# A change to a kernel

A Trainium2 kernel in raw Bass. Each change is traced through the code before it is run; then its result is given, and at the end why.

## The inputs

The reference program's inputs, by name, type and shape:

~~~text
x: float32 [64, 32, 256]
itok_B_1_198: int32 [64]
itok_B_0_7: int32 [64]
itok_B_0_6: int32 [64]
itok_B_0_15: int32 [64]
L0_cond_weights: float32 [200, 32, 32]
L0_attn_Wq: float32 [2048, 256]
L0_attn_Wk: float32 [2048, 256]
L0_attn_Wv: float32 [2048, 256]
L0_attn_Wg: float32 [2048, 256]
L0_attn_Wo: float32 [256, 2048]
L0_attn_Ws1: float32 [16, 256]
L0_attn_Ws2: float32 [1024, 16]
L0_attn_bs2: float32 [1024]
L0_attn_g_norm_weight: float32 [128]
L0_cond2_Wg: float32 [256, 1024]
L0_cond2_Wu: float32 [256, 1024]
L0_cond2_Wd: float32 [1024, 256]
L0_cond2_Ag: float32 [8, 256, 16]
L0_cond2_Bg: float32 [8, 16, 1024]
L0_cond2_Au: float32 [8, 256, 16]
L0_cond2_Bu: float32 [8, 16, 1024]
L0_cond2_Ad: float32 [8, 1024, 16]
L0_cond2_Bd: float32 [8, 16, 256]
L0_ffn_w1: float32 [682, 256]
L0_ffn_w3: float32 [682, 256]
L0_ffn_w2: float32 [256, 682]
L1_cond_W: float32 [256, 256]
L1_cond_A: float32 [8, 16, 256]
L1_cond_Bm: float32 [8, 256, 16]
L1_cond_scalings: float32 [8]
L1_attn_W_qkv: float32 [256, 768]
L1_attn_b_qkv: float32 [768]
L1_attn_W_dense: float32 [256, 256]
L1_attn_b_dense: float32 [256]
L1_cond2_W: float32 [16, 256, 256]
L1_cond2_b: float32 [16, 256]
L1_ffn_w_gate_up: float32 [1408, 256]
L1_ffn_w_down: float32 [256, 704]
~~~

## The kernel

This version passes the check below. Parts that the changes do not touch are left out, as marked.

~~~python
from contextlib import ExitStack
import concourse.bass as bass
from concourse import mybir
from concourse.bass import ds
F32 = mybir.dt.float32
F32R = mybir.dt.float32r
BF16 = mybir.dt.bfloat16
I32 = mybir.dt.int32
ALU = mybir.AluOpType
ACT = mybir.ActivationFunctionType
AX = mybir.AxisListType
P = 128
B, T, D = 64, 32, 256
BPG = P // T
G = B // BPG
KD = D // P
# ... lines 17 to 31 left out
def attention0(nc, k, xres, x, cond, wcond, w_slices, wo, ws1, ws2b, gnorm, rope_cos, rope_sin, maskA, mask01):
    with ExitStack() as ctx:
        sb, psum, sem = k.tools(ctx)
        ident = k.ident
        NW = -(-wcond.shape[0] // P)
        TW = T * T
        PART = KD * 4 * QW // PARTS
# ... lines 39 to 42 left out
        w_hi = sb("w_hi", [P, 2, KD * 4 * QW], F32R)
        w_lo = sb("w_lo", [P, 2, KD * 4 * QW], F32R)
# ... lines 45 to 52 left out
        idx_i = sb("idx_i", [P, B], I32)
        idx_f = sb("idx_f", [P, NW, B])
        hot = sb("hot", [P, NW, B])
# ... lines 56 to 67 left out
        th = sb("th", [P, QW])
# ... lines 69 to 73 left out
        am = sb("am", [P, QW])
# ... lines 75 to 100 left out
        last = wcond.shape[0] - P
# ... lines 102 to 114 left out
        table_in, idx_in, idx_cast, idx_cut, hot_set = [sem(n) for n in "table_in idx_in idx_cast idx_cut hot_set".split()]
# ... lines 116 to 125 left out
        w_in = sem("w_in")
# ... lines 127 to 143 left out
        g_tanh, g_silu = sem("g_tanh"), sem("g_silu")
        y_mm, y_add = sem("y_mm"), sem("y_add")
# ... lines 146 to 180 left out
            def split(n):
                slot, cols = n // G % 2, ds(n % G * SLICE, SLICE)
                pool.wait_ge(w_first, n - G + PARTS + 1)
                pool.tensor_tensor(w_lo[:, slot, cols], w_raw[:, n % RING, :], w_hi[:, slot, cols].bitcast(F32),
                                   ALU.subtract).then_inc(w_second, 1)
# ... lines 186 to 201 left out
            def step(i, nxt, more):
                if nxt:
                    rotate_q(i + 1)
                pool.wait_ge(ok_exp, i + 1)
                pool.tensor_tensor(exz[:, :], ex[:, :], enz[:, :], ALU.mult).then_inc(p_z, 1)
                if nxt:
                    rotate_k(i + 1)
                if more:
                    split(i + LEAD)
                norm(i)
# ... lines 212 to 401 left out
            def split(n):
                slot, cols = n // G % 2, ds(n % G * SLICE, SLICE)
                act.activation(w_hi[:, slot, cols], w_raw[:, n % RING, :], ACT.Copy).then_inc(w_first, 1)
# ... lines 405 to 517 left out
            def y_out(i):
                dve.wait_ge(y_mm, i + 1)
                xr = xres[:, ds(i % G, 1), :].rearrange("p a d -> p (a d)")
                dve.tensor_tensor(xr, OE[:, 0:D], xr, ALU.add).then_inc(y_add, 1)
# ... lines 522 to 587 left out
def mlp0(nc, k, xres, raw, following, idx, wg, wu, wd, ag, au, ad, bg, bu, bd, w1, w3, w2):
    F = wg.shape[2]
    FC = F // P
    W = 512
    RG = W // P
    NS = B * T // W
    BS = W // T
    H = w1.shape[2]
    HC = -(-H // P)
    hw = [min(P, H - m * P) for m in range(HC)]
# ... lines 598 to 600 left out
        sb, psum, sem = k.tools(ctx)
        def split(name, shape):
            return sb(name + "_hi", shape, F32R), sb(name + "_lo", shape, F32R)
# ... lines 604 to 610 left out
        ones = sb("ones", [P, P])
        idx_i, idx_f = sb("idx2_i", [P, B], I32), sb("idx2_f", [P, B])
        hot = sb("hot2", [P, B])
        x_st = sb("x_st2", [P, RG, D])
        xT = split("xT2", [P, KD, W])
# ... lines 616 to 618 left out
        th = sb("th2", [P, 2, W])
# ... lines 620 to 623 left out
        bank = [psum(f"m{i}", [P, W]) for i in range(8)]
# ... lines 625 to 630 left out
        following_in, ad_mm, h_last, f_last, ug_mask = [
            sem("m0_" + n) for n in "following_in ad_mm h_last f_last ug_mask".split()]
        w_in = [sem(f"m0_w_in{n}") for n in range(6)]
# ... lines 634 to 690 left out
            def step(i, nxt=True):
                for m in range(FC - 1):
                    h_low(pool, i * FC + m + 1, m, slice(0, P), h_first, h_second)
                    if isinstance(i, int) and i == 0 and m == 0:
                        low(pool, len(pieces) - 1, w_late)
                if nxt:
                    u_low(i + 1)
                for m in range(HC - 2):
                    h_low(pool, i * HC + m + 1, m, slice(0, hw[m]), f_first, f_second)
# ... lines 700 to 820 left out
            def xT_out(i):
                act.wait_ge(xT_tr, i + 1)
                for c in range(KD):
                    m = act.activation(xT[0][:, c, :], bank[c][:, :], ACT.Copy)
                m.then_inc(xT_first, 1)
# ... lines 826 to 875 left out
            def x_out(i):
                dve.tensor_copy(x_st[:, :, :], xres[:, ds(i * RG, RG), :]).then_inc(x_copy, 1)
# ... lines 878 to 990 left out
def weights1(sb, raw, idx, wc, aa, bm, scal, wqkv, bqkv, wden, bden, cneg, rcos, rsin):
# ... lines 992 to 997 left out
    idx_i = sb("idx3_i", [P, B], I32)[:, :]
    to = [idx_i, take(KD, D), take(KD, P), take(D), take(1), take(KD, 3 * D), take(3 * D), take(KD, D), take(D, rows=1),
          take(T), take(4), take(4)]
    of = [idx.partition_broadcast(P), wc, aa, bm, scal, wqkv, bqkv.partition_broadcast(P), wden, bden.unsqueeze(0),
          cneg, rcos, rsin]
    return to, list(zip(to, of))
def attention1(nc, k, xres, here, last):
    idx_i, wc_s, aa_s, bm_s, scal_s, wqkv_s, bqkv_s, wden_s, bden_s, cneg_s, rcos_s, rsin_s = here
    HD, NH = 16, 16
    with ExitStack() as ctx:
        sb, psum, sem = k.tools(ctx)
        ones = sb("ones3", [1, P])
        idx_f, hot = sb("idx3_f", [P, B]), sb("hot3", [P, B])
        x_st, xT, am_, cT = sb("x_st3", [P, D]), sb("xT3", [P, KD, P]), sb("am3", [P, P]), sb("cT3", [P, KD, P])
        qk = sb("qk3", [P, 2 * NH, 32])
        r1, r2 = sb("r1", [P, 2 * NH, 4]), sb("r2", [P, 2 * NH, 4])
# ... lines 1014 to 1019 left out
        S = psum("S3", [P, 4, 512])
# ... lines 1021 to 1023 left out
        O = psum("O3", [P, 512])
        (following_in, ones_set, idx_cast, hot_set, x_copy, xT_tr, xT_ev, a_mm, a_mask, c_mm, cT_ev, qk_mm, v_mm, qk_add,
         v_add, r_cos, r_sin, r_sum, qT_tr, kT_tr, qT_ev, kT_ev, s_mm, s_cut, s_max, s_sub, s_exp, s_sum, s_rec, e_tr,
         o_mm, o_nrm, oT_tr, oT_ev, y_mm, y_add, pads) = [sem("a1_" + n) for n in (
# ... lines 1028 to 1036 stand in the diff
            return [t[:, ds(r, 1), :].rearrange("p a c -> p (a c)") if len(t.shape) == 3 else t[:, ds(r, 1)] for t in w], n
        block = ctx.enter_context(nc.Block())
        @block.sync
        def _(sp):
            for to, of in last.loads[:2]:
                sp.dma_start(to, of).then_inc(w_in, 16)
# ... lines 1043 to 1048 stand in the diff
            pool.memset(qk[:, :, :], 0.0).then_inc(pads, 1)
            def front(g):
                pool.wait_ge(qk_add, g + 1)
                rot = qk[:, :, 0:4]
                swapped = rot.rearrange("p h (s d) -> p h s d", s=2)[:, :, ::-1, :]
                cos = rcos_s[:, :].unsqueeze(1).to_broadcast([P, 2 * NH, 4])
                sin = rsin_s[:, :].rearrange("p (s d) -> p s d", s=2).unsqueeze(1).to_broadcast([P, 2 * NH, 2, 2])
                pool.tensor_tensor(r1[:, :, :], rot, cos, ALU.mult).then_inc(r_cos, 1)
                pool.tensor_tensor(r2[:, :, :].rearrange("p h (s d) -> p h s d", s=2), swapped, sin, ALU.mult).then_inc(r_sin, 1)
                pool.wait_ge(r_cos, g + 1)
                pool.wait_ge(r_sin, g + 1)
# ... lines 1060 to 1065 stand in the diff
            def turn_x(g):
                pe.wait_ge(x_copy, g + 1)
                pe.wait_ge(v_add, g)
                for c in range(KD):
                    m = pe.transpose(A[:, c * P:(c + 1) * P], x_st[:, c * P:(c + 1) * P], k.ident[:, :])
                m.then_inc(xT_tr, 1)
# ... lines 1072 to 1080 left out
            def condition(g):
                pe.wait_ge(a_mask, g + 1)
                for oc in range(KD):
                    cols = slice(oc * P, (oc + 1) * P)
# ... lines 1085 to 1098 left out
            def turn_qk(g, then=True):
                pe.wait_ge(r_sum, g + 1)
                for n, (bank, done) in enumerate(((QK, qT_tr), (KT, kT_tr))):
                    if n == 1:
                        pe.wait_ge(kT_ev, g)
                    for a in range(4):
# ... lines 1105 to 1108 left out
                        src = qk[:, n * NH + 4 * a:n * NH + 4 * a + 4, :].rearrange("p h d -> p (h d)")
                        m = pe.transpose(bank[:, a * P:(a + 1) * P], src, k.ident[:, :])
                    m.then_inc(done, 1)
            def score(a, r, b):
                rows, cols = slice(32 * r, 32 * r + HD), slice(b * T, (b + 1) * T)
# ... lines 1114 to 1177 left out
        def _(act):
            def x_out(g):
                act.activation(x_st[:, :], xres[:, ds(g, 1), :].rearrange("p a d -> p (a d)"), ACT.Copy).then_inc(x_copy, 1)
            def xT_out(g):
                act.wait_ge(xT_tr, g + 1)
                act.activation(xT[:, :, :].rearrange("p c r -> p (c r)"), A[:, 0:D], ACT.Copy).then_inc(xT_ev, 1)
            def c_out(g):
                act.wait_ge(c_mm, g + 1)
                act.activation(cT[:, :, :].rearrange("p c r -> p (c r)"), A[:, 0:D], ACT.Copy).then_inc(cT_ev, 1)
            def qk_out(g):
                for t_, bank, tr, ev in ((qT, QK, qT_tr, qT_ev), (kT, KT, kT_tr, kT_ev)):
                    act.wait_ge(tr, g + 1)
                    act.wait_ge(s_mm, g)
                    act.activation(t_[:, :, :].rearrange("p c r -> p (c r)"), bank[:, :], ACT.Copy).then_inc(ev, 1)
            def soft(g):
                act.wait_ge(s_sub, g + 1)
                act.activation(ex[:, :, :], sh[:, :, :], ACT.Exp, scale=HD ** -0.5).then_inc(s_exp, 1)
# ... lines 1195 to 1205 stand in the diff
                soft(g)
                if far:
                    xT_out(g + 2)
# ... lines 1209 to 1216 stand in the diff
            c_out(0)
            qk_out(0)
# ... lines 1219 to 1233 stand in the diff
            dve.wait_ge(pads, 1)
            dve.tensor_copy(idx_f[:, :], idx_i[:, :]).then_inc(idx_cast, 1)
            dve.wait_ge(idx_cast, 1)
            dve.tensor_scalar(hot[:, :], idx_f[:, :], k.pcol[:, 0:1], scal_s[:, 0:1], ALU.is_equal, ALU.mult).then_inc(hot_set, 1)
            dve.wait_ge(hot_set, 1)
# ... lines 1239 to 1250 left out
            def cut(g):
# ... lines 1252 to 1264 left out
            def total(g):
                dve.tensor_reduce(sm[:, :], ex[:, :, :], AX.X, ALU.add).then_inc(s_sum, 1)
                dve.wait_ge(s_sum, g + 1)
                dve.reciprocal(rs[:, :].rearrange("p (a b) -> p b a", b=4), sm[:, :].rearrange("p (b a) -> p b a", b=4)).then_inc(s_rec, 1)
            def o_out(g):
                dve.wait_ge(o_mm, g + 1)
                dve.wait_ge(s_rec, g + 1)
                dve.tensor_tensor(heads(o[:, :]), heads(O[:, 0:D]), rs[:, :].unsqueeze(2).to_broadcast([P, NH, HD]),
                                  ALU.mult).then_inc(o_nrm, 1)
            def y_out(g):
                dve.wait_ge(y_mm, g + 1)
# ... lines 1276 to 1282 stand in the diff
                dve.tensor_scalar(sc, am, 1.0 / QMAX, QEPS, ALU.mult, ALU.max).then_inc(wq_scale, 1)
# ... lines 1284 to 1294 stand in the diff
                cut(g)
                soft(g)
# ... lines 1297 to 1317 left out
            step(G - 1, nxt=False, far=False, prep=True)
            o_out(G - 1)
            y_out(G - 1)
# ... lines 1321 to 1626 stand in the diff
    with ExitStack() as whole:
        made = []
        def tools(ctx):
            def sb(name, shape, dt=F32):
                return ctx.enter_context(nc.sbuf_tensor(name, shape, dt))
            def psum(name, shape, dt=F32):
                return ctx.enter_context(nc.psum_tensor(name, shape, dt))
            def sem(name):
                made.append(nc.alloc_semaphore(name=name))
                return made[-1]
# ... lines 1637 to 1643 left out
        sb, _, sem = tools(whole)
        k.ident = sb("ident", [P, P])
        k.pcol = sb("pcol", [P, 1])
        k.prow = sb("prow", [P, 1])
        xres = sb("xres", [P, G, D])
        first = sem("first")
        with nc.Block() as block:
            @block.sync
            def _(sp):
                sp.dma_start(k.ident[:, :], a["identity"]).then_inc(first, 16)
                sp.dma_start(k.pcol[:, :], a["pcol"]).then_inc(first, 16)
                sp.dma_start(k.prow[:, :], a["prow"]).then_inc(first, 16)
                sp.wait_ge(first, 48)
# ... lines 1657 to 1659 left out
        here1, loads1 = weights1(sb, raw, *[a[n] for n in ATT1])
        mlp0(nc, k, xres, raw, loads1, *[a[n] for n in MLP0])
# ... lines 1662 to 1672 stand in the diff
        return a.reshape(a.shape[0] // n, n, a.shape[1]).transpose(1, 0, 2)
    def ranks(a):
        return rows(a.transpose(1, 0, 2).reshape(a.shape[1], P))
# ... lines 1676 to 1685 left out
    return {
# ... lines 1687 to 1697 left out
        "wc": rows(i["L1_cond_W"].T), "aa": rows(i["L1_cond_A"].reshape(P, D).T),
        "bm": i["L1_cond_Bm"].transpose(0, 2, 1).reshape(P, D), "scal": np.repeat(i["L1_cond_scalings"], 16).reshape(P, 1),
# ... lines 1700 to 1706 stand in the diff
    import numpy as np
    def rotary(width):
        inv = 1.0 / np.float32(10000.0) ** (np.arange(0, width, 2, dtype=np.float32) / width)
        angle = np.arange(T, dtype=np.float32)[:, None] * inv[None].astype(np.float32)
        c, s = np.cos(angle), np.sin(angle)
        return np.tile(np.concatenate([c, c], 1), (BPG, 1)), np.tile(np.concatenate([-s, s], 1), (BPG, 1))
    j, t = np.arange(P)[:, None], np.arange(P)[None]
    seen = ((j // T == t // T) & (j <= t)).astype(np.float32)
    cos0, sin0 = rotary(DK)
    cos1, sin1 = rotary(4)
# ... lines 1717 to 1722 stand in the diff
        "cneg": np.tile(later, (BPG, 1)), "rcos1": cos1, "rsin1": sin1,
    }
# ... lines 1725 to 1738 left out
~~~

## The check

Each version is built for the chip and then run in the instruction-level simulator with its race detector on. The run must end, and the outputs must be finite and agree with the reference within bounds. A version can fail by a data race, a semaphore race, a deadlock, NaN or inf, wrong values, a read of memory that it has not written, or a refusal by the build. The simulator fills memory that was never written with NaN and refuses most reads of bytes that still belong to an earlier tile. The race detector takes semaphore waits and drains, with what follows from them, as order. Queue order serves between TensorE's matmuls and transposes, except in the row-tile case below; on another engine it does not order a compute instruction's write after an earlier compute instruction's read, whatever the distance. It also counts as data races, when nothing orders them, two engines on one PSUM bank and 32-partition quadrant, reads included; two matmuls from different row tiles of one tiling mode into one bank and quadrant; and two Pool instructions in which different Q7 cores both read or both write the same 16 partitions, the cores being counted from each operand's start partition. A wait on an engine's compute instruction covers its earlier compute instructions. Most reads of SBUF or PSUM bytes last written under another tensor's name are refused, padding included.

## Change 1, to the kernel above

~~~diff
--- before.py
+++ after.py
@@ -1028,9 +1028,10 @@
             "following_in ones_set idx_cast hot_set x_copy xT_tr xT_ev a_mm a_mask c_mm cT_ev qk_mm v_mm qk_add "
             "v_add r_cos r_sin r_sum qT_tr kT_tr qT_ev kT_ev s_mm s_cut s_max s_sub s_exp s_sum s_rec e_tr "
             "o_mm o_nrm oT_tr oT_ev y_mm y_add pads").split()]
-        w_in, wq_abs, wq_scale, wq_rec, wq_mul, wq_clip, wq_rnd, wq_int = [sem("a1_" + n) for n in (
-            "w_in wq_abs wq_scale wq_rec wq_mul wq_clip wq_rnd wq_int").split()]
-        PREP = G - 2 - last.R1
+        w_in, wq_abs, wq_scale, wq_rec, wq_rnd, wq_int = [sem("a1_" + n) for n in (
+            "w_in wq_abs wq_scale wq_rec wq_rnd wq_int").split()]
+        PREP = G - last.R2 - last.R1
+        e_hot, e_bias, idx4_cast = sem("a1_e_hot"), sem("a1_e_bias"), sem("a1_idx4_cast")
         def chunk(g):
             n = g - PREP
             w, r = (last.w1, n) if not isinstance(g, int) or n < last.R1 else (last.w2, n - last.R1)
@@ -1043,6 +1044,9 @@
             for to, of in last.loads[2:]:
                 sp.dma_start(to, of).then_inc(following_in, 16)
             sp.wait_ge(following_in, 16 * (len(last.loads) - 2))
+            for g in range(last.AHEAD):
+                last.gather(sp, g, following_in)
+            sp.wait_ge(following_in, 16 * (len(last.loads) - 2 + last.AHEAD * BPG))
         @block.gpsimd
         def _(pool):
             pool.memset(ones[:, :], 1.0).then_inc(ones_set, 1)
@@ -1060,6 +1064,17 @@
                 pool.tensor_tensor(rot, r1[:, :, :], r2[:, :, :], ALU.add).then_inc(r_sum, 1)
             with pool.Fori(0, G) as g:
                 front(g)
+            pool.wait_ge(following_in, 16 * (len(last.loads) - 2))
+            pool.tensor_copy(last.idx_f[:, :], last.idx_i[:, :]).then_inc(idx4_cast, 1)
+            pool.wait_ge(idx4_cast, 1)
+            pool.tensor_scalar(last.hot[:, :], last.idx_f[:, :], last.slot[:, 0:1], None, ALU.is_equal).then_inc(e_hot, 1)
+            pool.tensor_copy(last.be_s[:, :], last.be_raw[:, :]).then_inc(e_bias, 1)
+            pool.wait_ge(e_hot, 1)
+            pool.tensor_copy(last.hot_t[:, :, :], last.hot[:, :].unsqueeze(2).to_broadcast([last.BR, B, T])).then_inc(e_hot, 1)
+            low = slice(last.LOW, last.BR)
+            pool.wait_ge(e_hot, 2)
+            pool.wait_ge(e_bias, 1)
+            pool.tensor_tensor(last.be_s[low, :], last.be_raw[low, :], last.be_s[low, :].bitcast(F32), ALU.subtract).then_inc(e_bias, 1)
         @block.tensor
         def _(pe):
             pe.wait_ge(ones_set, 1)
@@ -1195,11 +1210,7 @@
             def oT_out(g):
                 act.wait_ge(oT_tr, g + 1)
                 act.activation(oT[:, :, :].rearrange("p c r -> p (c r)"), O[:, 0:D], ACT.Copy).then_inc(oT_ev, 1)
-            def rounded(g):
-                (w, _, _, _, q), n = chunk(g)
-                act.wait_ge(wq_rnd, n + 1)
-                act.activation(q, w, ACT.Copy, bias=-RND).then_inc(wq_int, 1)
-            def step(g, prev=True, far=True, farther=True, prep=False):
+            def step(g, prev=True, far=True, farther=True):
                 c_out(g + 1)
                 if prev:
                     oT_out(g - 1)
@@ -1209,8 +1220,6 @@
                 qk_out(g + 1)
                 if farther:
                     x_out(g + 3)
-                if prep:
-                    rounded(g)
             x_out(0)
             xT_out(0)
             x_out(1)
@@ -1219,15 +1228,12 @@
             xT_out(1)
             x_out(2)
             step(0, prev=False)
-            with act.Fori(1, PREP) as g:
+            with act.Fori(1, G - 3) as g:
                 step(g)
-            with act.Fori(PREP, G - 3) as g:
-                step(g, prep=True)
-            step(G - 3, farther=False, prep=True)
-            step(G - 2, far=False, farther=False, prep=True)
+            step(G - 3, farther=False)
+            step(G - 2, far=False, farther=False)
             oT_out(G - 2)
             soft(G - 1)
-            rounded(G - 1)
             oT_out(G - 1)
         @block.vector
         def _(dve):
@@ -1276,7 +1282,7 @@
                 xr = xres[:, ds(g, 1), :].rearrange("p a d -> p (a d)")
                 dve.tensor_tensor(xr, O[:, 0:D], xr, ALU.add).then_inc(y_add, 1)
             def rounding(g):
-                (w, am, sc, rc, _), n = chunk(g)
+                (w, am, sc, rc), n = chunk(g)
                 dve.wait_ge(w_in, 32)
                 dve.tensor_reduce(am, w, AX.X, ALU.max, apply_absolute_value=True).then_inc(wq_abs, 1)
                 dve.wait_ge(wq_abs, n + 1)
@@ -1284,11 +1290,10 @@
                 dve.wait_ge(wq_scale, n + 1)
                 dve.reciprocal(rc, sc).then_inc(wq_rec, 1)
                 dve.wait_ge(wq_rec, n + 1)
-                dve.tensor_tensor(w, w, rc.to_broadcast([P, int(w.shape[1])]), ALU.mult).then_inc(wq_mul, 1)
-                dve.wait_ge(wq_mul, n + 1)
-                dve.tensor_scalar(w, w, QMAX, -QMAX, ALU.min, ALU.max).then_inc(wq_clip, 1)
-                dve.wait_ge(wq_clip, n + 1)
-                dve.tensor_scalar(w, w, RND, None, ALU.add).then_inc(wq_rnd, 1)
+                dve.tensor_scalar(w, w, rc, RND, ALU.mult, ALU.add).then_inc(wq_rnd, 1)
+                if not isinstance(g, int) or n < last.R1:
+                    dve.wait_ge(wq_rnd, n + 1)
+                    dve.tensor_scalar(w, w, -RND, sc, ALU.add, ALU.mult).then_inc(wq_int, 1)
             def step(g, prev=True, nxt=True, far=True, prep=False):
                 if prev:
                     o_out(g - 1)
@@ -1321,306 +1326,306 @@
 QMAX, QEPS = 127.0, 1e-8
 RND = 12582912.0
 class Last:
-    def __init__(self, sb, idx, we, be, w1, w2):
-        NE, self.R1, self.R2 = be.shape[0], w1.shape[0] // P, w2.shape[0] // P
-        I1 = w2.shape[1]
-        self.idx_i, self.be_s, self.we_s = sb("idx4_i", [NE, B], I32), sb("be_s", [NE, D]), sb("we_s", [P, NE, KD, D])
-        self.w1 = (sb("w1r", [P, self.R1, D]), sb("am1", [P, self.R1]), sb("sc1", [P, self.R1]), sb("rc1", [P, self.R1]),
-                   sb("w1q", [P, self.R1, D], BF16))
-        self.w2 = (sb("w2r", [P, self.R2, I1]), sb("am2", [P, self.R2]), sb("sc2", [P, self.R2]), sb("rc2", [P, self.R2]),
-                   sb("w2q", [P, self.R2, I1], BF16))
+    AHEAD = 8
+    def __init__(self, sb, idx, we, be, slot, w1, w2):
+        self.we, self.NE = we, we.shape[0]
+        self.BR, self.LOW = be.shape[0], 2 * self.NE
+        self.R1, self.R2, self.I1 = w1.shape[0] // P, w2.shape[0] // P, w2.shape[1]
+        self.idx_i, self.idx_f = sb("idx4_i", [self.BR, B], I32), sb("idx4_f", [self.BR, B])
+        self.slot, self.hot = sb("slot4", [self.BR, 1]), sb("hot4", [self.BR, B])
+        self.hot_t = sb("hot4_t", [self.BR, B, T], F32R)
+        self.be_raw, self.be_s = sb("be_raw", [self.BR, D]), sb("be_s", [self.BR, D], F32R)
+        self.ring = sb("we_ring", [P, self.AHEAD, BPG, KD, D])
+        self.w1 = (sb("w1r", [P, self.R1, D]), sb("am1", [P, self.R1]), sb("sc1", [P, self.R1]), sb("rc1", [P, self.R1]))
+        self.w2 = (sb("w2r", [P, self.R2, self.I1]), sb("am2", [P, self.R2]), sb("sc2", [P, self.R2]), sb("rc2", [P, self.R2]))
         self.loads = [(self.w1[0][:, :, :], w1.rearrange("(c p) d -> p c d", p=P)),
                       (self.w2[0][:, :, :], w2.rearrange("(c p) d -> p c d", p=P)),
-                      (self.idx_i[:, :], idx.partition_broadcast(NE)), (self.be_s[:, :], be), (self.we_s[:, :, :, :], we)]
-def mlp1(nc, k, xres, out, last, be, w1):
-    NE = be.shape[0]
-    I1 = w1.shape[0] // 2
-    R1 = w1.shape[0] // P
-    R2 = last.R2
+                      (self.idx_i[:, :], idx.partition_broadcast(self.BR)), (self.be_raw[:, :], be), (self.slot[:, :], slot)]
+    def gather(self, sp, g, done):
+        for b in range(BPG):
+            e = sp.value_load(self.idx_i[0:1, g * BPG + b:g * BPG + b + 1], min_val=0, max_val=self.NE - 1)
+            sp.dma_start(self.ring[:, g % self.AHEAD, b, :, :],
+                         self.we[ds(e, 1), :, :, :].rearrange("e p c d -> (e p) c d")).then_inc(done, 16)
+def mlp1(nc, k, xres, out, last):
+    I1, R1, R2, AHEAD = last.I1, last.R1, last.R2, last.AHEAD
     HC = -(-I1 // P)
     hw = [min(P, I1 - m * P) for m in range(HC)]
+    W1 = R1 * P
+    NB = -(-W1 // 512)
     with ExitStack() as ctx:
         sb, psum, sem = k.tools(ctx)
-        idx_i, be_s, we_s = last.idx_i, last.be_s, last.we_s
-        (_, _, sc1, _, w1q), (_, _, sc2, _, w2q) = last.w1, last.w2
-        w1qT, w2qT = sb("w1qT", [P, KD, R1 * P], BF16), sb("w2qT", [P, HC, D], BF16)
-        dg = sb("dg", [P, R1 + R2, P])
-        ones = sb("ones4", [P, P])
-        sw1, sw2 = sb("sw1", [P, R1 * P]), sb("sw2", [P, D])
-        idb = sb("idb", [P, P], BF16)
-        idx_f, hot = sb("idx4_f", [NE, B]), sb("hot4", [NE, B])
-        x_st, xTm = sb("x_st4", [P, D]), sb("xTm", [P, BPG, KD, P])
-        hot_st = sb("hot_st", [NE, BPG, T])
-        y_s = sb("y4", [P, 2, D])
-        yq = sb("yq", [P, D], BF16)
-        yqT = sb("yqT", [P, KD, P], BF16)
+        be_s, hot_t, ring = last.be_s, last.hot_t, last.ring
+        (w1r, _, _, _), (w2r, _, sc2, _) = last.w1, last.w2
+        w1_hi, w1_lo = sb("w1_hi", [P, KD, W1], F32R), sb("w1_lo", [P, KD, W1], F32R)
+        w2qT = sb("w2qT", [P, HC, D], BF16)
+        dg, ones, sw2 = sb("dg4", [P, R2, P]), sb("ones4", [P, P]), sb("sw2", [P, D])
+        xT = sb("xT4", [P, 2, KD, P])
+        ys, yqT = sb("y4", [P, 2, D]), sb("yqT", [P, 2, KD, P], F32R)
         row = sb("row4", [P, 4, 8])
-        gu = sb("gu", [P, R1 * P])
-        th, hh, hr = sb("th4", [P, I1]), sb("hh4", [P, I1]), sb("hr4", [P, I1])
-        hq, hqT = sb("hq4", [P, I1], BF16), sb("hqT4", [P, HC, P], BF16)
+        th, hh, hr = sb("th4", [P, I1]), sb("hh4", [P, I1]), sb("hr4", [P, 2, HC * P])
+        hqT = sb("hqT4", [P, 2, HC, P], BF16)
         xo = sb("xo4", [P, 2, D])
-        XT, Y, YT, GU, HT, DN = (psum("XT4", [P, 512]), psum("Y4", [P, 512]), psum("YT4", [P, 1024], BF16),
-                                 psum("GU4", [P, 1536]), psum("HT4", [P, 1024], BF16), psum("DN4", [P, 512]))
-        (wq_tr, dg_set, dg_mm, dg_ev, ones_set, z_set, idx_cast,
-         hot_set, hot_copy, x_copy, xT_tr, xT_ev, y_mm, y_ev, y_abs, y_sc, y_rec, y_clip, y_int, y_tr, yT_ev, gu_mm,
-         gu_ev, sxh, g_tanh, g_t, h_mul, h_abs, sxx, h_sc, h_sc2, h_rec, h_rs, h_rnd, h_clip, h_int, h_tr, hT_ev, d_mm, d_ev, x_add, st) = [
-            sem("m1_" + n) for n in (
-            "wq_tr dg_set dg_mm dg_ev ones_set z_set idx_cast "
-            "hot_set hot_copy x_copy xT_tr xT_ev y_mm y_ev y_abs y_sc y_rec y_clip y_int y_tr yT_ev gu_mm "
-            "gu_ev sxh g_tanh g_t h_mul h_abs sxx h_sc h_sc2 h_rec h_rs h_rnd h_clip h_int h_tr hT_ev d_mm d_ev x_add st").split()]
-        st2 = [st, sem("m1_st_odd")]
-        wq_ev = [sem("m1_wq_ev_even"), sem("m1_wq_ev_odd")]
-        turns = []
-        for c in range(KD):
-            for r0 in range(0, R1, 8):
-                r1 = min(r0 + 8, R1)
-                turns.append(([w1q[:, r, c * P:(c + 1) * P] for r in range(r0, r1)], P, w1qT[:, c, r0 * P:r1 * P]))
-        for r in range(R2):
-            turns.append(([w2q[:, r, m * P:(m + 1) * P] for m in range(HC - 1)], P, w2qT[:, 0:HC - 1, r * P:(r + 1) * P]))
-        turns.append(([w2q[:, r, (HC - 1) * P:I1] for r in range(R2)], hw[-1], w2qT[0:hw[-1], HC - 1, :]))
-        DG = 4
-        diags = [(n, min(n + DG, R1)) for n in range(0, R1, DG)] + [(R1, R1 + R2)]
-        def turned(n):
-            sources, w, to = turns[n]
-            of = [YT, HT][n % 2][0:w, 0:len(sources) * P]
-            return to, of.rearrange("p (m c) -> p m c", c=P) if len(to.shape) == 3 else of
+        XY, Y, GU, HT, DN = (psum("XY4", [P, 512]), psum("Y4", [P, 512]), psum("GU4", [P, NB * 512]), psum("HT4", [P, 1024]),
+                             psum("DN4", [P, 512]))
+        (pads, w_tr, w_hi, w_lo, w2_tr, w2_first, w2_second, dg_set, dg_mm, dg_ev, more_in, xT_tr, xT_ev, y_mm, y_abs, y_sc, y_rec, y_rnd,
+         y_sq, y_tr, yT_ev, gu_mm, g_tanh, h_gate, h_mul, h_abs, h_top, h_rec, h_fac, h_rnd, h_tr, hT_ev, d_mm, d_ev, x_add,
+         st) = [sem("m1_" + n) for n in (
+             "pads w_tr w_hi w_lo w2_tr w2_first w2_second dg_set dg_mm dg_ev more_in xT_tr xT_ev y_mm y_abs y_sc y_rec y_rnd "
+             "y_sq y_tr yT_ev gu_mm g_tanh h_gate h_mul h_abs h_top h_rec h_fac h_rnd h_tr hT_ev d_mm d_ev x_add "
+             "st").split()]
+        TURNED = [[(GU, 0)], [(HT, 0), (DN, 1024)]]
+        BANKS = [(n * 512, min((n + 1) * 512, W1)) for n in range(NB)]
+        def turned(c, a, b):
+            if c == 0:
+                return GU[:, a:b]
+            return HT[:, a:b] if b <= 1024 else DN[:, a - 1024:b - 1024]
+        def parts(a, b):
+            cut = min(max(I1, a), b)
+            return [(x, y, f) for x, y, f in ((a, cut, 0.5), (cut, b, 1.0)) if x < y]
         block = ctx.enter_context(nc.Block())
         @block.sync
         def _(sp):
-            def store(i, e):
-                sp.wait_ge(x_add, i * 2 + e + 1)
-                sp.dma_start(out[ds((i * 2 + e) * P, P), :], xo[:, e, :]).then_inc(st2[e], 16)
-            with sp.Fori(0, G // 2) as i:
-                store(i, 0)
-                store(i, 1)
-            for e in range(2):
-                sp.wait_ge(st2[e], 16 * (G // 2))
+            def store(g):
+                sp.wait_ge(x_add, g + 1)
+                sp.dma_start(out[g * P:(g + 1) * P, :], xres[:, g, :]).then_inc(st, 16)
+            for g in range(G - AHEAD):
+                sp.wait_ge(y_mm, g + 1)
+                last.gather(sp, g + AHEAD, more_in)
+                if g >= 4:
+                    store(g - 4)
+            for g in range(G - AHEAD - 4, G):
+                store(g)
+            sp.wait_ge(st, 16 * G)
         @block.gpsimd
         def _(pool):
-            pool.memset(ones[:, :], 1.0).then_inc(ones_set, 1)
-            pool.memset(xTm[:, :, :, :], 0.0).then_inc(z_set, 1)
-            pool.tensor_copy(idb[:, :], k.ident[:, :]).then_inc(ones_set, 1)
-            pool.wait_ge(hot_set, 1)
-            pool.tensor_copy(hot_st[:, :, :], hot[:, 0:BPG].unsqueeze(2).to_broadcast([NE, BPG, T])).then_inc(hot_copy, 1)
-            for n, (a, b) in enumerate(diags):
-                sc = sc1[:, a:b] if b <= R1 else sc2[:, a - R1:b - R1]
-                pool.tensor_tensor(dg[:, a:b, :], k.ident[:, :].unsqueeze(1).to_broadcast([P, b - a, P]),
-                                   sc.unsqueeze(2).to_broadcast([P, b - a, P]), ALU.mult).then_inc(dg_set, 1)
-            def stationary(g):
-                pool.wait_ge(y_mm, g)
-                pool.tensor_copy(hot_st[:, :, :], hot[:, ds(g * BPG, BPG)].unsqueeze(2).to_broadcast([NE, BPG, T])).then_inc(hot_copy, 1)
-            with pool.Fori(1, G) as g:
-                stationary(g)
+            pool.memset(hr[:, :, :], RND).then_inc(pads, 1)
+            pool.memset(w2qT[:, :, :], 0.0).then_inc(pads, 1)
+            pool.memset(ones[:, :], 1.0 / QMAX).then_inc(pads, 1)
+            for r in range(R2):
+                pool.tensor_scalar(dg[:, r, :], k.ident[:, :], sc2[:, r:r + 1], None, ALU.mult).then_inc(dg_set, 1)
+            def square(g):
+                pool.wait_ge(y_sc, g + 1)
+                s = row[:, g % 4, 1:2]
+                pool.tensor_tensor(row[:, g % 4, 3:4], s, s, ALU.mult).then_inc(y_sq, 1)
+            def add(g):
+                pool.wait_ge(d_ev, g + 1)
+                pool.tensor_tensor(xres[:, g, :], xres[:, g, :], xo[:, g % 2, :], ALU.add).then_inc(x_add, 1)
+            square(0)
+            square(1)
+            for g in range(G):
+                if g + 2 < G:
+                    square(g + 2)
+                if g >= 1:
+                    add(g - 1)
+            add(G - 1)
         @block.tensor
         def _(pe):
             def turn_x(g):
-                pe.wait_ge(x_copy, g + 1)
+                if g >= 1:
+                    pe.wait_ge(xT_ev, g)
                 for c in range(KD):
-                    m = pe.transpose(XT[:, c * P:(c + 1) * P], x_st[:, c * P:(c + 1) * P], k.ident[:, :])
+                    m = pe.transpose(XY[:, c * P:(c + 1) * P], xres[:, g, c * P:(c + 1) * P], k.ident[:, :])
                 m.then_inc(xT_tr, 1)
             def experts(g):
                 pe.wait_ge(xT_ev, g + 1)
-                pe.wait_ge(hot_copy, g + 1)
-                pe.wait_ge(y_ev, g)
-                pe.matmul(Y[:, 0:D], hot_st[:, :, :].rearrange("e b t -> e (b t)"), be_s[:, :], start=True, stop=False)
-                for b in range(BPG):
-                    e = pe.value_load(idx_i[0:1, ds(g * BPG + b, 1)], min_val=0, max_val=NE - 1)
+                if g >= AHEAD:
+                    pe.wait_ge(more_in, 16 * BPG * (g - AHEAD + 1))
+                if g >= 1:
+                    pe.wait_ge(y_rnd, g)
+                hot = hot_t[:, g * BPG:(g + 1) * BPG, :].rearrange("e b t -> e (b t)")
+                pe.matmul(Y[:, 0:D], hot, be_s[:, :], start=True, stop=False)
+                for c in range(KD):
+                    for b in range(BPG):
+                        rows = slice(b * T, (b + 1) * T)
+                        m = pe.matmul(Y[rows, 0:D], xT[:, g % 2, c, rows], ring[:, g % AHEAD, b, c, :], start=False,
+                                      stop=(c == KD - 1), tile_position=(0, b * T))
+                m.then_inc(y_mm, 1)
+            def turn_y(g):
+                pe.wait_ge(y_rnd, g + 1)
+                if g >= 1:
+                    pe.wait_ge(yT_ev, g)
+                for c in range(KD):
+                    m = pe.transpose(XY[:, D + c * P:D + (c + 1) * P], ys[:, g % 2, c * P:(c + 1) * P], k.ident[:, :])
+                m.then_inc(y_tr, 1)
+            def gate_up(g):
+                pe.wait_ge(yT_ev, g + 1)
+                for n, (a, b) in enumerate(BANKS):
+                    if g >= 1 and n < 2:
+                        pe.wait_ge((h_gate, h_mul)[n], g)
                     for c in range(KD):
-                        m = pe.matmul(Y[:, 0:D], xTm[:, b, c, :], we_s[:, ds(e, 1), c, :], start=False,
-                                      stop=(b == BPG - 1 and c == KD - 1))
-                m.then_inc(y_mm, 1)
-            def gate_up(g):
-                pe.wait_ge(y_int, g + 1)
-                for c in range(KD):
-                    m = pe.transpose(YT[:, c * P:(c + 1) * P], yq[:, c * P:(c + 1) * P], idb[:, :])
-                m.then_inc(y_tr, 1)
-                pe.wait_ge(yT_ev, g + 1)
-                pe.wait_ge(gu_ev, g)
-                for n in range(0, R1 * P, 512):
-                    cols = slice(n, min(n + 512, R1 * P))
-                    for c in range(KD):
-                        m = pe.matmul(GU[:, cols], yqT[:, c, :], w1qT[:, c, cols], start=(c == 0), stop=(c == KD - 1))
-                m.then_inc(gu_mm, 1)
+                        pe.matmul(GU[:, a:b], yqT[:, g % 2, c, :], w1_hi[:, c, a:b], start=(c == 0), stop=False)
+                        m = pe.matmul(GU[:, a:b], yqT[:, g % 2, c, :], w1_lo[:, c, a:b], start=False, stop=(c == KD - 1))
+                    m.then_inc(gu_mm, 1)
             def turn_h(g):
-                pe.wait_ge(h_int, g + 1)
+                pe.wait_ge(h_rnd, g + 1)
+                if g >= 1:
+                    pe.wait_ge(hT_ev, g)
                 for m in range(HC):
-                    q = pe.transpose(HT[0:hw[m], m * P:(m + 1) * P], hq[:, m * P:m * P + hw[m]], idb[:, :])
+                    q = pe.transpose(HT[:, m * P:(m + 1) * P], hr[:, g % 2, m * P:(m + 1) * P], k.ident[:, :])
                 q.then_inc(h_tr, 1)
             def down(g):
                 pe.wait_ge(hT_ev, g + 1)
-                pe.wait_ge(d_ev, g)
+                if g >= 1:
+                    pe.wait_ge(d_ev, g)
                 for m in range(HC):
-                    q = pe.matmul(DN[:, 0:D], hqT[0:hw[m], m, :], w2qT[0:hw[m], m, :], start=(m == 0), stop=(m == HC - 1))
+                    q = pe.matmul(DN[:, 0:D], hqT[:, g % 2, m, :], w2qT[:, m, :], start=(m == 0), stop=(m == HC - 1))
                 q.then_inc(d_mm, 1)
-            def step(g, front=True, back=True, x=True):
-                if front:
+            def turn_w1(c):
+                for a, b in BANKS:
+                    for r in range(a // P, b // P):
+                        m = pe.transpose(turned(c, r * P, (r + 1) * P), w1r[:, r, c * P:(c + 1) * P], k.ident[:, :])
+                    m.then_inc(w_tr, 1)
+            def turn_w2(r):
+                pe.wait_ge(w_lo, (NB, 2 * NB)[r])
+                for m in range(HC):
+                    q = pe.transpose([GU, HT][r][0:hw[m], m * P:(m + 1) * P], w2r[:, r, m * P:m * P + hw[m]], k.ident[:, :])
+                q.then_inc(w2_tr, 1)
+            turn_x(0)
+            turn_w1(0)
+            turn_x(1)
+            turn_w1(1)
+            experts(0)
+            turn_x(2)
+            turn_w2(0)
+            turn_w2(1)
+            pe.wait_ge(pads, 3)
+            pe.wait_ge(dg_set, R2)
+            pe.matmul(DN[:, 0:D], ones[:, :], dg[:, :, :].rearrange("p n c -> p (n c)"), start=True, stop=True).then_inc(dg_mm, 1)
+            experts(1)
+            turn_y(0)
+            pe.wait_ge(w2_first, 1)
+            for g in range(G):
+                gate_up(g)
+                if g >= 1:
+                    turn_h(g - 1)
+                else:
+                    pe.wait_ge(w2_second, 1)
+                    pe.wait_ge(dg_ev, 1)
+                if g + 1 < G:
+                    turn_y(g + 1)
+                if g + 3 < G:
+                    turn_x(g + 3)
+                if g + 2 < G:
                     experts(g + 2)
-                if back:
-                    turn_h(g)
-                if x:
-                    turn_x(g + 3)
-                if back:
-                    down(g)
-                if front:
-                    gate_up(g + 2)
-            turn_x(0)
-            experts(0)
-            turn_x(1)
-            pe.wait_ge(ones_set, 2)
-            for n, (sources, w, _) in enumerate(turns):
-                if n >= 2:
-                    pe.wait_ge(wq_ev[n % 2], n // 2)
-                for j, src in enumerate(sources):
-                    m = pe.transpose([YT, HT][n % 2][0:w, j * P:(j + 1) * P], src, idb[:, :])
-                m.then_inc(wq_tr, 1)
-                if 1 <= n <= len(diags):
-                    a, b = diags[n - 1]
-                    pe.wait_ge(dg_set, n)
-                    to = GU[:, a * P:b * P] if b <= R1 else DN[:, 0:D]
-                    pe.matmul(to, ones[:, :], dg[:, a:b, :].rearrange("p n c -> p (n c)"),
-                              start=True, stop=True).then_inc(dg_mm, 1)
-            pe.wait_ge(dg_ev, 1)
-            pe.wait_ge(wq_ev[0], (len(turns) + 1) // 2)
-            pe.wait_ge(wq_ev[1], len(turns) // 2)
-            gate_up(0)
-            step(-1, back=False)
-            step(0)
-            with pe.Fori(1, G - 3) as g:
-                step(g)
-            step(G - 3, x=False)
-            step(G - 2, front=False, x=False)
-            step(G - 1, front=False, x=False)
+                if g >= 1:
+                    down(g - 1)
+            turn_h(G - 1)
+            down(G - 1)
         @block.scalar
         def _(act):
-            def x_out(g):
-                act.activation(x_st[:, :], xres[:, ds(g, 1), :].rearrange("p a d -> p (a d)"), ACT.Copy).then_inc(x_copy, 1)
             def xT_out(g):
                 act.wait_ge(xT_tr, g + 1)
-                act.wait_ge(y_mm, g)
-                for b in range(BPG):
-                    cols = slice(b * T, (b + 1) * T)
-                    m = act.activation(xTm[:, b, :, cols], XT[:, 0:D].rearrange("p (c r) -> p c r", c=KD)[:, :, cols], ACT.Copy)
-                m.then_inc(xT_ev, 1)
-            def y_out(g):
-                act.wait_ge(y_clip, g + 1)
-                act.activation(yq[:, :], y_s[:, g % 2, :], ACT.Copy, bias=-RND).then_inc(y_int, 1)
+                if g >= 2:
+                    act.wait_ge(y_mm, g - 1)
+                act.activation(xT[:, g % 2, :, :].rearrange("p c r -> p (c r)"), XY[:, 0:D], ACT.Copy).then_inc(xT_ev, 1)
+            def yT_out(g):
                 act.wait_ge(y_tr, g + 1)
-                act.activation(yqT[:, :, :].rearrange("p c r -> p (c r)"), YT[:, 0:D], ACT.Copy).then_inc(yT_ev, 1)
+                act.activation(yqT[:, g % 2, :, :].rearrange("p c r -> p (c r)"), XY[:, D:2 * D], ACT.Copy,
+                               bias=-RND).then_inc(yT_ev, 1)
             def gate(g):
-                act.wait_ge(gu_ev, g + 1)
-                act.wait_ge(sxh, g + 1)
-                act.activation(th[:, :], gu[:, 0:I1], ACT.Tanh, scale=row[:, g % 4, 3:4]).then_inc(g_tanh, 1)
-            def h_out(g):
-                act.wait_ge(h_clip, g + 1)
-                act.activation(hq[:, :], hr[:, :], ACT.Copy, bias=-RND).then_inc(h_int, 1)
+                for n in range(2):
+                    a, b = n * 512, min((n + 1) * 512, I1)
+                    act.wait_ge(gu_mm, NB * g + n + 1)
+                    act.activation(th[:, a:b], GU[:, a:b], ACT.Tanh, scale=row[:, g % 4, 1:2]).then_inc(g_tanh, 1)
+            def hT_out(g):
                 act.wait_ge(h_tr, g + 1)
-                act.activation(hqT[:, 0:HC - 1, :].rearrange("p c r -> p (c r)"), HT[:, 0:(HC - 1) * P], ACT.Copy)
-                act.activation(hqT[0:hw[-1], HC - 1, :], HT[0:hw[-1], (HC - 1) * P:HC * P], ACT.Copy).then_inc(hT_ev, 1)
-            def step(g, front=True, mid=True, back=True, x=True, far=True):
-                if back:
-                    h_out(g)
-                if x:
+                act.activation(hqT[:, g % 2, :, :].rearrange("p c r -> p (c r)"), HT[:, 0:HC * P], ACT.Copy,
+                               bias=-RND).then_inc(hT_ev, 1)
+            def w1_high(c):
+                for n, (a, b) in enumerate(BANKS):
+                    act.wait_ge(w_tr, c * NB + n + 1)
+                    for x, y, f in parts(a, b):
+                        m = act.activation(w1_hi[:, c, x:y], turned(c, x, y), ACT.Copy, scale=f)
+                    m.then_inc(w_hi, 1)
+            xT_out(0)
+            w1_high(0)
+            xT_out(1)
+            w1_high(1)
+            xT_out(2)
+            act.wait_ge(w2_tr, 1)
+            act.wait_ge(pads, 2)
+            act.activation(w2qT[:, 0:HC - 1, 0:P], GU[:, 0:(HC - 1) * P].rearrange("p (m c) -> p m c", c=P), ACT.Copy, bias=-RND)
+            act.activation(w2qT[0:hw[-1], HC - 1, 0:P], GU[0:hw[-1], (HC - 1) * P:HC * P], ACT.Copy, bias=-RND).then_inc(w2_first, 1)
+            yT_out(0)
+            for g in range(G):
+                gate(g)
+                if g >= 1:
+                    hT_out(g - 1)
+                if g + 1 < G:
+                    yT_out(g + 1)
+                if g + 3 < G:
                     xT_out(g + 3)
-                if far:
-                    x_out(g + 4)
-                if front:
-                    y_out(g + 2)
-                if mid:
-                    gate(g + 1)
-            x_out(0)
-            act.wait_ge(z_set, 1)
-            xT_out(0)
-            x_out(1)
-            for n in range(0, len(turns), 2):
-                act.wait_ge(wq_tr, n + 1)
-                act.activation(*turned(n), ACT.Copy).then_inc(wq_ev[0], 1)
-            xT_out(1)
-            x_out(2)
-            y_out(0)
-            step(-1, back=False)
-            with act.Fori(0, G - 4) as g:
-                step(g)
-            step(G - 4, far=False)
-            step(G - 3, x=False, far=False)
-            step(G - 2, front=False, x=False, far=False)
-            step(G - 1, front=False, mid=False, x=False, far=False)
+            hT_out(G - 1)
         @block.vector
         def _(dve):
-            dve.tensor_copy(idx_f[:, :], idx_i[:, :]).then_inc(idx_cast, 1)
-            dve.wait_ge(idx_cast, 1)
-            dve.tensor_scalar(hot[:, :], idx_f[:, :], k.prow[0:NE, 0:1], None, ALU.is_equal).then_inc(hot_set, 1)
+            def w1_low(c):
+                for n, (a, b) in enumerate(BANKS):
+                    dve.wait_ge(w_hi, c * NB + n + 1)
+                    for x, y, f in parts(a, b):
+                        m = dve.scalar_tensor_tensor(out=w1_lo[:, c, x:y], in0=turned(c, x, y), scalar=f,
+                                                     in1=w1_hi[:, c, x:y].bitcast(F32), op0=ALU.mult, op1=ALU.subtract)
+                    m.then_inc(w_lo, 1)
             def front(g):
                 r = row[:, g % 4, :]
-                ys = y_s[:, g % 2, :]
                 dve.wait_ge(y_mm, g + 1)
                 dve.tensor_reduce(r[:, 0:1], Y[:, 0:D], AX.X, ALU.max, apply_absolute_value=True).then_inc(y_abs, 1)
                 dve.wait_ge(y_abs, g + 1)
                 dve.tensor_scalar(r[:, 1:2], r[:, 0:1], 1.0 / QMAX, QEPS, ALU.mult, ALU.max).then_inc(y_sc, 1)
                 dve.wait_ge(y_sc, g + 1)
                 dve.reciprocal(r[:, 2:3], r[:, 1:2]).then_inc(y_rec, 1)
-                dve.tensor_scalar(r[:, 3:4], r[:, 1:2], 0.5, None, ALU.mult).then_inc(sxh, 1)
                 dve.wait_ge(y_rec, g + 1)
-                dve.tensor_scalar(ys, Y[:, 0:D], r[:, 2:3], QMAX, ALU.mult, ALU.min).then_inc(y_ev, 1)
-                dve.wait_ge(y_ev, g + 1)
-                dve.tensor_scalar(ys, ys, -QMAX, RND, ALU.max, ALU.add).then_inc(y_clip, 1)
-                dve.wait_ge(sxh, g + 1)
-                dve.tensor_tensor(r[:, 4:5], r[:, 3:4], r[:, 1:2], ALU.mult).then_inc(sxx, 1)
-            def mid(g):
-                dve.wait_ge(gu_mm, g + 1)
-                dve.tensor_tensor(gu[:, :], GU[:, 0:R1 * P], sw1[:, :], ALU.mult).then_inc(gu_ev, 1)
-            def hid(g):
-                r = row[:, g % 4, :]
-                dve.wait_ge(g_tanh, g + 1)
-                dve.scalar_tensor_tensor(out=hh[:, :], in0=th[:, :], scalar=1.0, in1=gu[:, 0:I1], op0=ALU.add, op1=ALU.mult).then_inc(g_t, 1)
-                dve.wait_ge(g_t, g + 1)
-                dve.tensor_tensor(hr[:, :], hh[:, :], gu[:, I1:2 * I1], ALU.mult).then_inc(h_mul, 1)
+                if g >= 2:
+                    dve.wait_ge(y_tr, g - 1)
+                dve.tensor_scalar(ys[:, g % 2, :], Y[:, 0:D], r[:, 2:3], RND, ALU.mult, ALU.add).then_inc(y_rnd, 1)
+            def hidden(g):
+                dve.wait_ge(g_tanh, 2 * g + 2)
+                dve.scalar_tensor_tensor(out=hh[:, :], in0=th[:, :], scalar=1.0, in1=GU[:, 0:I1], op0=ALU.add,
+                                         op1=ALU.mult).then_inc(h_gate, 1)
+                dve.wait_ge(h_gate, g + 1)
+                dve.wait_ge(gu_mm, NB * g + NB)
+                if g >= 2:
+                    dve.wait_ge(h_tr, g - 1)
+                dve.tensor_tensor(hr[:, g % 2, 0:I1], hh[:, :], GU[:, I1:2 * I1], ALU.mult).then_inc(h_mul, 1)
+            def quantise(g):
+                r, h = row[:, g % 4, :], hr[:, g % 2, 0:I1]
                 dve.wait_ge(h_mul, g + 1)
-                dve.tensor_reduce(r[:, 5:6], hr[:, :], AX.X, ALU.max, apply_absolute_value=True).then_inc(h_abs, 1)
+                dve.tensor_reduce(r[:, 4:5], h, AX.X, ALU.max, apply_absolute_value=True).then_inc(h_abs, 1)
                 dve.wait_ge(h_abs, g + 1)
-                dve.wait_ge(sxx, g + 1)
-                dve.tensor_tensor(r[:, 6:7], r[:, 5:6], r[:, 4:5], ALU.mult).then_inc(h_sc, 1)
-                dve.wait_ge(h_sc, g + 1)
-                dve.tensor_scalar(r[:, 6:7], r[:, 6:7], 1.0 / QMAX, QEPS, ALU.mult, ALU.max).then_inc(h_sc2, 1)
-                dve.wait_ge(h_sc2, g + 1)
-                dve.reciprocal(r[:, 7:8], r[:, 6:7]).then_inc(h_rec, 1)
+                dve.wait_ge(y_sq, g + 1)
+                dve.tensor_scalar(r[:, 5:6], r[:, 4:5], r[:, 3:4], QMAX * QEPS, ALU.mult, ALU.max).then_inc(h_top, 1)
+                dve.wait_ge(h_top, g + 1)
+                dve.reciprocal(r[:, 6:7], r[:, 5:6]).then_inc(h_rec, 1)
                 dve.wait_ge(h_rec, g + 1)
-                dve.tensor_tensor(r[:, 7:8], r[:, 7:8], r[:, 4:5], ALU.mult).then_inc(h_rs, 1)
-                dve.wait_ge(h_rs, g + 1)
-                dve.tensor_scalar(hr[:, :], hr[:, :], r[:, 7:8], QMAX, ALU.mult, ALU.min).then_inc(h_rnd, 1)
-                dve.wait_ge(h_rnd, g + 1)
-                dve.tensor_scalar(hr[:, :], hr[:, :], -QMAX, RND, ALU.max, ALU.add).then_inc(h_clip, 1)
-            def back(g, e, i):
+                dve.tensor_scalar(r[:, 7:8], r[:, 6:7], r[:, 3:4], QMAX, ALU.mult, ALU.mult).then_inc(h_fac, 1)
+                dve.wait_ge(h_fac, g + 1)
+                dve.tensor_scalar(h, h, r[:, 7:8], RND, ALU.mult, ALU.add).then_inc(h_rnd, 1)
+            def back(g):
                 dve.wait_ge(d_mm, g + 1)
-                dve.wait_ge(st2[e], 16 * i)
-                dve.scalar_tensor_tensor(out=xo[:, e, :], in0=DN[:, 0:D], scalar=row[:, g % 4, 6:7], in1=sw2[:, :],
+                if g >= 2:
+                    dve.wait_ge(x_add, g - 1)
+                dve.scalar_tensor_tensor(out=xo[:, g % 2, :], in0=DN[:, 0:D], scalar=row[:, g % 4, 5:6], in1=sw2[:, :],
                                          op0=ALU.mult, op1=ALU.mult).then_inc(d_ev, 1)
-                dve.wait_ge(d_ev, g + 1)
-                xr = xres[:, ds(g, 1), :].rearrange("p a d -> p (a d)")
-                dve.tensor_tensor(xo[:, e, :], xo[:, e, :], xr, ALU.add).then_inc(x_add, 1)
-            def step(g, e=0, i=0, ahead=True, mid_=True, behind=True):
-                if ahead:
+            dve.wait_ge(pads, 1)
+            w1_low(0)
+            w1_low(1)
+            front(0)
+            dve.wait_ge(w2_tr, 2)
+            dve.wait_ge(pads, 2)
+            dve.tensor_scalar(w2qT[:, 0:HC - 1, P:D], HT[:, 0:(HC - 1) * P].rearrange("p (m c) -> p m c", c=P), -RND, None, ALU.add)
+            dve.tensor_scalar(w2qT[0:hw[-1], HC - 1, P:D], HT[0:hw[-1], (HC - 1) * P:HC * P], -RND, None, ALU.add).then_inc(w2_second, 1)
+            dve.wait_ge(dg_mm, 1)
+            dve.tensor_copy(sw2[:, :], DN[:, 0:D]).then_inc(dg_ev, 1)
+            front(1)
+            for g in range(G):
+                if g >= 1:
+                    quantise(g - 1)
+                hidden(g)
+                if g + 2 < G:
                     front(g + 2)
-                if mid_:
-                    mid(g + 1)
-                if behind:
-                    back(g, e, i)
-                if mid_:
-                    hid(g + 1)
-            front(0)
-            for n in range(1, len(turns), 2):
-                dve.wait_ge(wq_tr, n + 1)
-                dve.tensor_copy(*turned(n)).then_inc(wq_ev[1], 1)
-            dve.wait_ge(dg_mm, len(diags))
-            dve.tensor_copy(sw1[:, :], GU[:, 0:R1 * P])
-            dve.tensor_copy(sw2[:, :], DN[:, 0:D]).then_inc(dg_ev, 1)
-            step(-1, behind=False)
-            step(0, 0, 0)
-            step(1, 1, 0)
-            with dve.Fori(1, G // 2 - 1) as i:
-                step(i * 2, 0, i)
-                step(i * 2 + 1, 1, i)
-            step(G - 2, 0, G // 2 - 1, ahead=False)
-            step(G - 1, 1, G // 2 - 1, ahead=False, mid_=False)
+                if g >= 1:
+                    back(g - 1)
+            quantise(G - 1)
+            back(G - 1)
 class Kit:
     pass
 def build(nc, a, out):
@@ -1662,11 +1667,11 @@
         last = Last(sb, *[a[n] for n in MLP1])
         attention1(nc, k, xres, here1, last)
         renew()
-        mlp1(nc, k, xres, out, last, a["be"], a["w1i"])
+        mlp1(nc, k, xres, out, last)
 ATT0 = "x cond wcond w_slices wo ws1 ws2b gnorm rope_cos rope_sin mask_scale mask01".split()
 MLP0 = "ada0 wg wu wd ag au ad bg bu bd w1 w3 w2".split()
 ATT1 = "ada1 wc aa bm scal wqkv1 bqkv1 wden bden cneg rcos1 rsin1".split()
-MLP1 = "expert we be w1i w2i".split()
+MLP1 = "expert we be slot w1i w2i".split()
 def layout(i):
     import numpy as np
     def rows(a, n=P):
@@ -1700,7 +1705,7 @@
         "wqkv1": rows(i["L1_attn_W_qkv"][:, by_part]), "bqkv1": i["L1_attn_b_qkv"][by_part],
         "wden": rows(i["L1_attn_W_dense"]), "bden": i["L1_attn_b_dense"],
         "expert": i["itok_B_0_15"],
-        "we": i["L1_cond2_W"].reshape(-1, KD, P, D).transpose(2, 0, 1, 3), "be": i["L1_cond2_b"],
+        "we": i["L1_cond2_W"].reshape(-1, KD, P, D).transpose(0, 2, 1, 3), "be": np.concatenate([i["L1_cond2_b"]] * 3),
         "w1i": i["L1_ffn_w_gate_up"], "w2i": i["L1_ffn_w_down"],
     }
 def constants():
@@ -1717,6 +1722,7 @@
     later = np.where(np.arange(T)[None] > np.arange(T)[:, None], np.float32(-1e30), np.float32(0))
     return {
         "identity": np.eye(P, dtype=np.float32),
+        "slot": np.where(np.arange(3 * 16) // 16 == 1, -1, np.arange(3 * 16) % 16).astype(np.float32).reshape(3 * 16, 1),
         "pcol": (np.arange(P) // 16).astype(np.float32).reshape(P, 1), "prow": np.arange(P, dtype=np.float32).reshape(P, 1),
         "rope_cos": np.tile(cos0, (1, HQ)), "rope_sin": np.tile(sin0, (1, HQ)),
         "mask_scale": np.tile(seen * np.float32(DK ** -0.5), (1, HQ)), "mask01": np.tile(seen, (1, HQ)),
~~~

### Trace

1. Hunks in order.
 - a1 semaphores: wq_mul and wq_clip go; `PREP = G - last.R2 - last.R1`; e_hot, e_bias and idx4_cast are new.
 - SP in attention1: 8 gathers of BPG=4 DMAs each into `ring`, on following_in.
 - Pool in attention1: builds idx_f, hot, hot_t, be_s.
 - Act in attention1: `rounded` and its loop split go.
 - DVE `rounding`: fewer operations; w1 is dequantised in place, w2 keeps +RND.
 - Last: ring, hot_t, slot, be_raw; bf16 copies go.
 - mlp1: rewritten and unrolled; PSUM XY, Y, GU, HT, DN; SP refills the ring and stores from xres.
 - Layout and constants: `we` transposed, `be` tripled, `slot` added.

2. PREP. G=16 and R2=D/P=2, so G-R2-R1 equals the old G-2-R1. `chunk` returns one entry per tuple member; the tuples now have four, and `(w, am, sc, rc), n` unpacks four. The closing line is `self.w1 = (..., sb("rc1", ...))`.

3. Rounding. `tensor_scalar(w, w, rc, RND, mult, add)` follows the wq_rec wait. The second operation follows `wait_ge(wq_rnd, n + 1)`. For int g with n >= R1 it is skipped, so w2 stays at RND+q; the mlp1 evacuations of w2 subtract RND. Dropping the clip leaves |q| at 127 after rounding, since sc >= am/127. Values are consistent.

4. Does following_in admit a false 48? Three loads give 48, and the gathers are issued only after SP itself waits for 48. Pool's 48 therefore needs all three. SP's last wait is 16*(3+32)=560, the full total. Closed.

5. Pool bias work. The wait on idx4_cast 1 precedes the hot write, e_hot 1 precedes hot_t, and e_bias 1 precedes the subtract on rows 32:48, a legal quadrant start. Slot rows 0-15 and 32-47 match 0..15 and rows 16-31 hold -1, so hi + lo bias is summed once. Closed.

6. PSUM space in mlp1. With W1 between 1025 and 1536, NB=3 (the old GU of 1536 columns bounds it). XY 1 + Y 1 + GU 3 + HT 2 + DN 1 = 8 banks. It fits. SBUF cannot be totalled, since `raw` and the attention1 tensors are partly left out.

7. GU hand-over. `gate_up(g)` waits for h_gate >= g before bank 0 and h_mul >= g before bank 1. h_gate(g-1) follows both tanh reads. While PE fills bank 1, Act reads bank 0 under gu_mm >= 3g+1; DVE reads the gate columns after g_tanh 2g+2, when only bank 2 may still be written. Closed.

8. Weight turning. Bank n of turned(c) is read by Act under w_tr, then by DVE under w_hi, then reused under w_lo 3 or 6. GU is reused after w2_first, HT after w2_second, and DN after dg_ev. Closed.

9. hr and hh. `hr[:, g % 2]` is rewritten after h_tr >= g-1; `hh` after h_mul >= g in quantise(g-1). Pads hold RND and become 0 after the bias. Algebra: GU gate is halved, row 3 is s², row 5 is the top, sw2 carries 1/QMAX. It agrees with the old scaling.

10. XY holds two things: `XY[:, c*P...]` for x (columns 0:256) and `XY[:, D + c*P...]` for y (columns 256:512). It is [P, 512] fp32, that is 2048 bytes, exactly one bank on all four quadrants. The old version kept XT and YT as separate tensors. Is a PE write to one half ordered against an Act read of the other?

11. Loop trip g=0 on PE: gate_up(0), waits on w2_second and dg_ev, `turn_y(1)` with y_tr reaching 2, then `turn_x(3)`. turn_x(3) waits only for `xT_ev >= 3`, meaning xT_out(2). On Act, xT_out(2) comes before w2_first and yT_out(0), while yT_out(1) comes after gate(0). yT_out(1) waits `y_tr >= 2` and then reads XY[:, 256:512]. So turn_x(3) writes XY[:, 0:256] with nothing making it wait for yT_ev 2, and yT_out(1) has nothing making it wait for turn_x(3).

12. Could another wait cover it? The next PE wait on yT_ev is in gate_up(1), after turn_x(3). The earlier yT_ev >= 1 covers yT_out(0) only. No cover exists. At a middle trip, g=7, turn_x(10) waits xT_ev >= 10 (xT_out(9)), while yT_out(8) reads after y_tr 9: the same gap. It repeats to g=12, the last trip with a turn_x.

13. The opposite pair: turn_y(0) waits y_rnd >= 1. front(0) follows w1_low(1), which covers Act only up to w1_high(1). xT_out(2), reading XY[:, 0:256], comes later on Act and is uncovered, although turn_x(2) was issued before. That is the first unordered pair.

14. The Trainium skill's PSUM page says different columns of one bank and quadrant still collide for two engines, reads included. The check counts such a pair as a data race. Disjoint halves do not help.

15. The experts' matmuls: the bias matmul starts the group on all quadrants, then column tiles (0, 32b) accumulate. All are row tile 0. Y is reread only under y_mm and rewritten under y_rnd >= g. Closed.

16. Ring refill. SP waits y_mm >= g+1, so slot g%8 is free. Experts(8) waits more_in >= 64, yet gather(9) is issued on y_mm >= 2 without any wait on more_in. The skill's DMA page says two DMAs in flight on one semaphore can fill each other's count. So 64 can be met while one of gather(8)'s DMAs is unfinished: a second fault, met later, at loop g=6.

17. Deadlock: store(0) needs x_add 1, which needs down(0) in PE's trip 1; gathers for tiles 8 to 12 precede it, and tile 13 is needed at trip 11. No cycle. SP's many value_load calls use registers whose allocation is not shown.

18. Weighing: the XY bank conflict between PE and Act starts in the prologue and recurs nearly every trip, with turn_x issued directly behind turn_y while Act is released to read. It precedes the more_in ambiguity. The forecast is a data race by PSUM bank conflict.

Verdict before the run: it fails with a data race (chance of passing: 6 in 100).

### Result

The version failed with a data race.

~~~text
PsumBankConflict: PSUM bank conflict (core 0): PE WRITE(XY4) and the earlier Activation READ(XY4) both use PSUM bank 0, partitions 0-31, and nothing orders them: the earlier instruction is Activation instruction #1112 and engine PE is only synchronized with Activation instructions through #1111.
Prior Instruction I-6856 : ACT Activation wait:S[m1_y_mm]>=1 out=[dt.float32@xT4_set:[[512, 128], [1, 256]]] in=[dt.float32@XY4_set:[[512, 128], [1, 256]], 0, 1, 0] func=ActivationFunctionType.Copy  update:S[m1_xT_ev]++1
Current Instruction I-6076 :  PE Matmult wait:S[m1_y_rnd]>=1 out=[dt.float32@XY4_set+256:[[512, 128], [1, 128]]] in=[dt.float32@ident_set:[[128, 128], [1, 128]], dt.float32@y4_set:[[512, 128], [1, 128]]] start_tensor_calc=True stop_tensor_calc=True is_transpose=True tile_size=(128, 128) tile_position=(0, 0) 
~~~

## Trying a fix

Step 13 found it: PE's transpose at XY4_set+256, waiting m1_y_rnd>=1, is turn_y(0); Activation #1112, waiting m1_y_mm>=1, is xT_out(2), and PE is synchronized only through #1111. Steps 11 and 12 give the reverse pair, step 16 the more_in race; each needs a wait.

~~~diff
--- before.py
+++ after.py
@@ -1391,4 +1391,7 @@
             for g in range(G - AHEAD):
                 sp.wait_ge(y_mm, g + 1)
+                if g >= 1:
+                    pe_done = 16 * BPG * g
+                    sp.wait_ge(more_in, pe_done)
                 last.gather(sp, g + AHEAD, more_in)
                 if g >= 4:
@@ -1424,4 +1427,6 @@
                 if g >= 1:
                     pe.wait_ge(xT_ev, g)
+                if g >= 3:
+                    pe.wait_ge(yT_ev, g - 1)
                 for c in range(KD):
                     m = pe.transpose(XY[:, c * P:(c + 1) * P], xres[:, g, c * P:(c + 1) * P], k.ident[:, :])
@@ -1443,4 +1448,5 @@
             def turn_y(g):
                 pe.wait_ge(y_rnd, g + 1)
+                pe.wait_ge(xT_ev, min(max(g + 2, 3), G))
                 if g >= 1:
                     pe.wait_ge(yT_ev, g)
~~~

Every turn into XY now waits for the evacuation of the preceding turn: turn_y(0) and turn_y(1) for xT_ev 3, turn_y(15) for 16, turn_x(3) for yT_ev 2. Act needs only turns issued earlier on PE to reach these counts, so no cycle arises. Each gather starts after the previous one has landed, so more_in is exact. PSUM and SBUF totals are unchanged. A hidden fault later in the loop remains the main risk. Chance of passing: 85 in 100.

The patched version passed the check.

The run confirms the patched version under the check; it was not run on a chip. The patch cures the fault: both directions on `XY` are ordered. The `more_in` wait was not tested alone. It gives up overlap between successive gathers, and SP's later stores also wait behind it. "Act needs only turns" is false: `xT_out(2)` also waits for `y_mm` 1, and `yT_out(g + 1)` stands behind `gate(g)`, which waits for `gu_mm`.

## Why change 1 failed

The deciding rule is in the Trainium skill's PSUM page and the message: accesses by two engines to one bank and quadrant conflict when nothing orders them, disjoint columns included. Before the change the separate PSUM tensors `XT` and `YT` kept these accesses apart. By that page an overlap on trn2 raises `PSUM_COLLISION` and mostly corrupts the read, so a chip is exposed. Whether this pair overlaps in time was not run.

The trace in hindsight. The trace's verdict was right.

Step 13 decided it, as the first unordered pair, with steps 10 and 14 supplying the shared bank and the rule. Steps 11 and 12 hold for the opposite pair, which the message does not reach.

Step 16's second fault was not reported by any run. By the code and the DMA page it stands in the failing version: `more_in` >= 64 can be met with part of `gather(9)`'s counts. In the patched version SP waits for `more_in` to reach `16 * BPG * g` before the next gather, so the later increments are ordered after the counted ones.

Step 6 rests on an inferred range of `W1`, and `NB` = 3 in later steps follows from it. Steps 6 and 17 leave the SBUF total and register allocation open; the build reached the simulator.

To carry over. When a change puts two formerly separate PSUM tensors into one bank, check that every two accesses by different engines to a shared 32-partition quadrant of it are ordered, reads and disjoint columns included, in both directions and in the prologue too.
